# A change to a kernel

A Trainium2 kernel in raw Bass. Each change is traced through the code before it is run; then its result is given, and at the end why.

## The inputs

From the reference program:

~~~python
kernel_name = 'mk_gnn_preln_d2_gnn_r8_20d13c'
~~~

The reference program's inputs, by name, type and shape:

~~~text
x: float32 [1250, 512]
src: int32 [20000]
dst: int32 [20000]
L0_gnn_norm1_g: float32 [512]
L0_gnn_norm1_b: float32 [512]
L0_gnn_norm2_g: float32 [512]
L0_gnn_norm2_b: float32 [512]
L0_gnn_W_conv: float32 [512, 512]
L0_gnn_b_conv: float32 [512]
L0_gnn_Wq: float32 [512, 512]
L0_gnn_Wk: float32 [512, 512]
L0_gnn_Wv: float32 [512, 512]
L0_gnn_Wo: float32 [512, 512]
L0_gnn_proj: float32 [256, 64]
L1_gnn_eps: float32 []
L1_gnn_W1: float32 [512, 1024]
L1_gnn_b1: float32 [1024]
L1_gnn_g1: float32 [1024]
L1_gnn_be1: float32 [1024]
L1_gnn_W2: float32 [1024, 512]
L1_gnn_b2: float32 [512]
L1_gnn_g2: float32 [512]
L1_gnn_be2: float32 [512]
~~~

## The kernel

This version passes the check below. Parts that the changes do not touch are left out, as marked.

~~~python
from contextlib import ExitStack
import concourse.bass as bass
from concourse import mybir
F32 = mybir.dt.float32
F32R = mybir.dt.float32r
F16 = mybir.dt.float16
F8 = mybir.dt.float8e4
I32 = mybir.dt.int32
U8 = mybir.dt.uint8
ALU = mybir.AluOpType
ACT = mybir.ActivationFunctionType
AX = mybir.AxisListType
P = 128
KIB = 1024
N, D, HID, E = 1250, 512, 1024, 20000
HEADS, DH, M, MAXN = 8, 64, 256, 256
LN_EPS = BN_EPS = 1e-5
KEPS = 1e-6
T = 10
L = N // T
FB = D // P
HB = HID // P
CH = 125
NCH = E // CH
G = 8
Q = 4
W = 50
NW = N // W
CODES = T * W
BIG = 16
COLS = [(0, 450), (450, 400), (850, 400)]
NC = len(COLS)
Y_TILES = [(0, 1), (1, 2), (2, 4), (4, 6), (6, 8), (8, 10)]
Y_PIECES = [(a * L, b * L) for a, b in Y_TILES]
Y_OF = [next(j for j, (a, b) in enumerate(Y_TILES) if a <= i < b) for i in range(T)]
WIN_SHIFT, WIN_MUL = 16, 1311
TILE_SHIFT, TILE_MUL = 17, 1049
assert all(d * WIN_MUL >> WIN_SHIFT == d // W and d * TILE_MUL >> TILE_SHIFT == d // L for d in range(N))
assert NCH == 160 and L * T == N and W * NW == N and CODES <= 512 and BIG * CH <= 2048
PARAMS = [("n1g", FB), ("n1b", FB), ("n2g", FB), ("n2b", FB), ("bc", FB),
          ("b1", HB), ("g1", HB), ("be1", HB), ("b2", FB), ("g2", FB), ("be2", FB)]
NPAR = sum(n for _, n in PARAMS)
# ... lines 43 to 45 left out
SLOTS = [s.split() for s in (
# ... lines 47 to 49 left out
STATS_AT = 6
assert len(SLOTS) == NW + 1
CONV_REST = ("C10 C20 C30 A01 A11 A21 A31 D2 A02 A12 A22 A32 C01 C11 C21 C31 C02 C12 C22 C32").split()
A_ORDER = [f"A{f}{c}" for c in range(NC) for f in range(FB)]
A1_FIRST = [(f, c) for f in (0, 1) for c in range(NC)]
A1_REST = [(f, c) for c in range(NC) for f in (2, 3)]
PAIR_BANKS = {f"UK{g}": (2, 3) for g in range(4)} | {f"{u}{g}": (4, 5) for g in range(4) for u in ("UQ", "QT")}
LONE_BANKS = {"K0": 2, "K1": 3, "Q0": 4, "Q1": 5, "TA0": 4, "TA1": 5, "WO0": 2, "WO1": 3, "C00": 4}
LONE_BANKS |= {name: 7 for name in ("hT1", "PT", "hT4", "N1", "N0", "hT9", "V0", "V1", "SPAN", "A00", "A10", "A20", "A30")}
REST_BANKS = (5, 6, 7, 2, 3, 4, 5, 6, 7, 0, 1, 2, 3, 4, 5, 6, 7, 0, 1, 2)
assert len(REST_BANKS) == len(CONV_REST)
def plan_banks():
    place, used = {}, [0] * 8
    def take(name, bank):
        place[name] = (bank, used[bank])
        used[bank] += 1
    take("codes", 2)
    take("ranges", 3)
    for slot in SLOTS:
        for name in slot:
            if name in PAIR_BANKS:
                for bank in PAIR_BANKS[name]:
                    take(f"{name}.{bank % 2}", bank)
            elif name != "WC":
                take(name, LONE_BANKS.get(name, 6))
    for name, bank in zip(CONV_REST, REST_BANKS):
        take(name, bank)
    for n, (f, c) in enumerate(A1_FIRST):
        take(f"B{f}{c}", n)
    for i in range(T):
        take(f"x{i}", 6)
        take(f"g{i}", 7)
    for n, (f, c) in enumerate(A1_REST):
        take(f"B{f}{c}", n)
    n = 6
    for b in range(HB):
        for c in range(NC):
            take(f"Z{b}{c}", n % 8)
            n += 1
    n = 0
    for f in range(FB):
        for c in range(NC):
            take(f"U{f}{c}", n % 6)
            n += 1
        for j in range(3):
            take(f"out{f}{j}", 6 + (3 * f + j) % 2)
    return place
PLACE = plan_banks()
W1_AT = (3, 7)
OUT_TILES = [(0, 4), (4, 8), (8, 10)]
class Own:
    def __init__(self, eng, sem):
        self.eng, self.sem, self.n = eng, sem, 0
    def mark(self, ins):
        self.n += 1
        ins.then_inc(self.sem, 1)
        return self.n
    def after(self, n):
        self.eng.wait_ge(self.sem, n)
    def step(self, ins):
        self.after(self.mark(ins))
def gnn_kernel(nc, x, src, dst, params, eps, w_conv, wq, wk, wv, wo, proj, w1, w2, out):
    with ExitStack() as ctx:
        sems = {}
        def sem(name):
            if name not in sems:
                sems[name] = ctx.enter_context(nc.semaphore(name))
            return sems[name]
        def place(name, shape, dt, kib):
            pad = nc.sbuf_tensor(name + "_at", [P, int(kib * KIB)], U8)
            pad.__enter__()
            it = nc.sbuf_tensor(name, shape, dt)
            t = it.__enter__()
            it.__exit__(None, None, None)
            pad.__exit__(None, None, None)
            return t
        iota_code = place("iota_code", [P, CODES], F16, 0.25)
        iota_lane = place("iota_lane", [P, P, G], F16, 1.25)
        ones16 = place("ones16", [P, P], F16, 3.25)
# ... lines 129 to 134 left out
        minus_half = place("minus_half", [P, T], F32, 6.53125)
        win_of_lane = place("win_of_lane", [NW, 1], F32, 6.59375)
        eps1 = place("eps1", [P, 1], F32, 6.625)
        eps_col = place("eps_col", [P, 1], F32, 6.65625)
# ... lines 139 to 148 left out
        mv_f = place("mv_f", [P, HB, 2], F32, 86.84375)
        mv_row = place("mv_row", [L, T, 2], F32, 86.90625)
        bn_tmp = place("bn_tmp", [P, 2, HB], F32, 87)
        bn_s = place("bn_s", [P, HB], F32, 87.09375)
        bn_t = place("bn_t", [P, HB], F32, 87.125)
        ln_tmp = place("ln_tmp", [L, 2, T], F32, 87.15625)
        var_eps = place("var_eps", [P, HB], F32, 7.65625)
# ... lines 156 to 164 left out
        AT = place("AT", [L, T, N], F16, 8)
# ... lines 166 to 169 left out
        hT = place("hT", [P, FB, N], F32, 65)
        ring = place("ring", [CH, 2, G, CODES], F16, 112.75)
        S = place("S", [CH, 2, P, G], F16, 128.5)
# ... lines 173 to 179 left out
        HR = T
        hring = place("hring", [L, HR, D], F32, 182.25)
        x_in = [place(f"x_in{n}", [L, 2, D], F32, at) for n, at in enumerate((174.25, 178.25, 32.5, 36.5, 40.5))]
        def x_tile(i):
            return x_in[i // 2][:, i % 2, :]
# ... lines 185 to 208 left out
        x1 = place("x1", [L, T, D], F32, 154)
# ... lines 210 to 222 left out
        banks = [ctx.enter_context(nc.psum_tensor(f"bank{i}", [P, 512], F32)) for i in range(8)]
        full = [sem(f"full{i}") for i in range(8)]
        free = [sem(f"free{i}") for i in range(8)]
        def open_group(eng, name):
            bank, turn = PLACE[name]
            if turn:
                eng.wait_ge(free[bank], turn)
            return banks[bank]
        def close_group(ins, name):
            ins.then_inc(full[PLACE[name][0]], 1)
        def read_group(eng, name):
            bank, turn = PLACE[name]
            eng.wait_ge(full[bank], turn + 1)
            return banks[bank]
        def free_group(ins, name):
            ins.then_inc(free[PLACE[name][0]], 1)
        def heads_of(name):
            g = int(name[2])
            return 2 * g, 2 * g + 1
        def pcol(name, k=0, n=1):
            return par[:, PAR0[name] + k:PAR0[name] + k + n]
        x_t = x.rearrange("(t l) d -> t l d", l=L)
        out_t = out.rearrange("(t l) d -> l t d", l=L)
        dst_t, src_t = (a.rearrange("(c e) -> c e", e=CH) for a in (dst, src))
        def w_t(w):
            return w.rearrange("(k p) n -> p k n", p=P)
        def load_x(eng, pair):
            i = 2 * pair
            eng.dma_start(x_in[pair][:], x_t[i:i + 2].rearrange("t l d -> l t d"))\
               .then_inc(sem(f"d_x{pair}"), 16)
        NCONST = 14
        block = ctx.enter_context(nc.Block())
        @block.sync
        def _(sp):
            for a, d in enumerate((dst_t, src_t)):
                sp.dma_start(edge[:, a, 0, :], d[0:P, :]).then_inc(sem("d_edge"), 16)
            sp.wait_ge(sem("s_epad"), 1)
            for a, d in enumerate((dst_t, src_t)):
                sp.dma_start(edge[0:NCH - P, a, 1, :], d[P:NCH, :]).then_inc(sem("d_edge"), 16)
            load_x(sp, 0)
            load_x(sp, 1)
            sp.dma_start(wB[:], w_t(wk)).then_inc(sem("d_wB"), 16)
            load_x(sp, 2)
            sp.dma_start(wA[:], w_t(wq)).then_inc(sem("d_wA"), 16)
            load_x(sp, 3)
            load_x(sp, 4)
            sp.wait_ge(full[PLACE["K1"][0]], PLACE["K1"][1] + 1)
            sp.dma_start(wB[:], w_t(wv)).then_inc(sem("d_wB"), 16)
            sp.wait_ge(full[PLACE["Q1"][0]], PLACE["Q1"][1] + 1)
            sp.dma_start(wA[:], w_t(wo)).then_inc(sem("d_wA"), 16)
            sp.wait_ge(full[PLACE["V1"][0]], PLACE["V1"][1] + 1)
            sp.dma_start(wB[:], w_t(w_conv)).then_inc(sem("d_wB"), 16)
            sp.wait_ge(full[PLACE["WO1"][0]], PLACE["WO1"][1] + 1)
            sp.wait_ge(sem("s_wc"), 1)
            for half in range(2):
                sp.dma_start(x1[:, 5 * half:5 * half + 5, :],
                             x_t[5 * half:5 * half + 5].rearrange("t l d -> l t d")).then_inc(sem(f"d_x1{half}"), 16)
            sp.wait_ge(full[PLACE["C32"][0]], PLACE["C32"][1] + 1)
            sp.dma_start(w1_s[:], w_t(w1)[:, 0:2, :]).then_inc(sem("d_w1"), 16)
            sp.wait_ge(sem("s_w1"), 1)
            sp.dma_start(w1_s[:], w_t(w1)[:, 2:4, :]).then_inc(sem("d_w1"), 16)
            sp.wait_ge(sem("s_w1"), 2)
            for f in range(FB):
                if f == 1:
                    sp.wait_ge(sem("s_x1h"), T)
                    sp.wait_ge(sem("s_hlb"), T)
                    sp.wait_ge(full[PLACE["g9"][0]], PLACE["g9"][1] + 1)
                if f == 2:
                    sp.wait_ge(full[PLACE["Z72"][0]], PLACE["Z72"][1] + 1)
                sp.dma_start(w2_s[f][:], w_t(w2)[:, :, f * P:(f + 1) * P]).then_inc(sem(f"d_w2{f}"), 16)
            for f in range(FB):
                for j, (t0, t1) in enumerate(OUT_TILES):
                    sp.wait_ge(sem("s_out"), 3 * f + j + 1)
                    sp.dma_start(out_t[:, t0:t1, f * P:(f + 1) * P], x1[:, t0:t1, f * P:(f + 1) * P])\
                      .then_inc(sem("d_out"), 16)
            sp.wait_ge(sem("d_out"), 16 * FB * len(OUT_TILES))
        @block.gpsimd
        def _(pool):
# ... lines 301 to 306 left out
            pool.iota(win_of_lane[:], [[0, 1]], base=0, channel_multiplier=1,
                      allow_small_or_imprecise_dtypes=True).then_inc(c, 1)
            pool.iota(chunk_down[:], [[-1, NCH]], base=NCH, channel_multiplier=0,
                      allow_small_or_imprecise_dtypes=True).then_inc(c, 1)
            pool.iota(chunk_up[:], [[1, NCH]], base=1, channel_multiplier=0,
                      allow_small_or_imprecise_dtypes=True).then_inc(c, 1)
            pool.iota(iota_lane[:], [[1, P], [0, G]], base=0, channel_multiplier=0,
                      allow_small_or_imprecise_dtypes=True).then_inc(c, 1)
            pool.iota(iota_code[:], [[1, CODES]], base=0, channel_multiplier=0,
                      allow_small_or_imprecise_dtypes=True).then_inc(c, 1)
            pool.memset(code[:, NCH:], -1e6).then_inc(c, 1)
            pool.memset(slo[:, NCH:], -1.0).then_inc(c, 1)
            pool.memset(minus_half[:], -0.5).then_inc(c, 1)
            pool.memset(ones16[:], 1.0).then_inc(c, 1)
            pool.memset(zeros16[:], 0.0).then_inc(c, 1)
            pool.memset(half2[:], 0.0).then_inc(c, 1)
            pool.wait_ge(c, NCONST - 2)
            pool.memset(half2[0:DH, 0:1], 0.5).then_inc(c, 1)
            pool.wait_ge(c, NCONST - 1)
            pool.memset(half2[DH:P, 1:2], 0.5).then_inc(c, 1)
            pool.wait_ge(c, NCONST)
            pool.memset(vaug[:, :, :, DH:], 1.0).then_inc(sem("s_vones"), 1)
            def row_scales(i, n, done):
                s, b = ln_s[:, i:i + n], ln_b[:, i:i + n]
                own.step(pool.tensor_tensor(s, ln_tmp[:, 0, i:i + n], minus_half[0:L, 0:n], ALU.pow))
                pool.tensor_tensor(b, ln_tmp[:, 1, i:i + n], s, ALU.mult).then_inc(done, 1)
            def batch_scales(k, n, g, b, done):
                s, t = bn_s[:, k:k + n], bn_t[:, k:k + n]
                own.step(pool.tensor_tensor(bn_tmp[:, 1, k:k + n], var_eps[:, k:k + n], minus_half[:, 0:n], ALU.pow))
                own.step(pool.tensor_tensor(s, bn_tmp[:, 1, k:k + n], g, ALU.mult))
                own.step(pool.tensor_tensor(bn_tmp[:, 0, k:k + n], mv_f[:, k:k + n, 0], s, ALU.mult))
                pool.tensor_tensor(t, b, bn_tmp[:, 0, k:k + n], ALU.subtract).then_inc(done, 1)
            def low_rows(i):
                pool.wait_ge(sem("s_hh"), i + 1)
                pool.tensor_tensor(hl[:, i, :], hring[:, i % HR, :], hh[:, i, :], ALU.subtract)\
                    .then_inc(sem("s_hl"), 1)
# ... lines 343 to 351 left out
            def low_conv(name):
                f, ci = int(name[1]), int(name[2])
                n = A_ORDER.index(name)
                pool.wait_ge(sem("s_agh"), n + 1)
                pool.tensor_tensor(conv_lo[ci][:, f, :], convf[:, n % 4, 0:COLS[ci][1]],
                                   conv_hi[ci][:, f, :].bitcast(F32), ALU.subtract).then_inc(sem("s_agl"), 1)
            for t, slot in enumerate(SLOTS):
# ... lines 359 to 361 left out
                for name in slot:
# ... lines 363 to 368 left out
                    if name[:2] == "MX":
                        for h in heads_of(name):
                            pool.wait_ge(sem("s_ek"), h + 1)
                            pool.tensor_scalar(kf[:, h % 4], kf[:, h % 4], 1.0 / 16, KEPS, ALU.mult, ALU.add)\
                                .then_inc(sem("s_kf"), 1)
                    if name[:2] == "UQ":
                        for h in heads_of(name):
                            pool.wait_ge(sem("s_eq"), h + 1)
                            pool.tensor_scalar(qf[:, h % 2], qf[:, h % 2], 1.0 / 16, KEPS, ALU.mult, ALU.add)\
                                .then_inc(sem("s_qf"), 1)
            for name in CONV_REST:
                if name[0] == "A":
                    low_conv(name)
            pool.wait_ge(sem("s_mv2"), 1)
            batch_scales(0, FB, pcol("n2g", 0, FB), pcol("n2b", 0, FB), sem("s_bn2"))
            def add_rows(i):
                pool.wait_ge(sem("s_hb"), i + 1)
                pool.wait_ge(sem("s_hhb"), i + 1)
                pool.tensor_tensor(x1[:, i, :], x1[:, i, :], hring1[:, i % 3, :], ALU.add).then_inc(sem("s_x1h"), 1)
            for i in range(T):
                pool.wait_ge(sem("s_mvb"), i + 1)
                row_scales(i, 1, sem("s_rsb"))
                if i:
                    add_rows(i - 1)
            add_rows(T - 1)
            n = 0
            def low_agg1(order):
                nonlocal n
                for f, ci in order:
                    c0, w = COLS[ci]
                    pool.wait_ge(sem("s_agh1"), n + 1)
                    pool.tensor_tensor(agg_lo[:, f, c0:c0 + w], aggf[:, n % 4, 0:w],
                                       agg_hi[:, f, c0:c0 + w].bitcast(F32), ALU.subtract)\
                        .then_inc(sem("s_agl1"), 1)
                    n += 1
            low_agg1(A1_FIRST)
            low_agg1(A1_REST)
            def low_z(b):
                pool.wait_ge(sem("s_ah"), b + 1)
                pool.tensor_tensor(a_lo[:, b, :], zr[:, b % 2, :], a_hi[:, b, :].bitcast(F32), ALU.subtract)\
                    .then_inc(sem("s_al"), 1)
            for b in range(HB):
                pool.wait_ge(sem("s_mvz"), b + 1)
                batch_scales(b, 1, pcol("g1", b), pcol("be1", b), sem("s_bnz"))
                if b < HB - 1:
                    low_z(b)
            for f in range(FB):
                pool.wait_ge(sem("s_mvu"), f + 1)
                batch_scales(f, 1, pcol("g2", f), pcol("be2", f), sem("s_bnu"))
        @block.scalar
        def _(act):
            act.wait_ge(sem("s_const"), NCONST)
            act.activation(tables[:], half2[:, 0:1], ACT.Copy)
            act.dma_start(par_r[:], params).then_inc(sem("d_par"), 16)
            for a in range(2):
                act.dma_start(proj_d[:, :, a * DH:(a + 1) * DH], proj.rearrange("(a p) d -> p a d", p=P))\
                   .then_inc(sem("d_par"), 16)
            act.dma_start(eps_col[:], eps.broadcast_to([P, 1])).then_inc(sem("d_par"), 16)
            def copy(o, i, scale=1.0):
                return act.activation(o, i, ACT.Copy, scale=scale)
            def rows_T(i):
                ps = read_group(act, f"hT{i}")
                free_group(copy(hT[:, :, i * L:(i + 1) * L],
                                ps[:, 0:FB * L].rearrange("p (f l) -> p f l", f=FB)), f"hT{i}")
            def rows_high(i):
                act.activation(hh[:, i, :], x_tile(i), ACT.Relu,
                               bias=ln_b[:, i:i + 1], scale=ln_s[:, i:i + 1]).then_inc(sem("s_hh"), 1)
            def rows(i):
                act.wait_ge(sem(f"d_x{i // 2}"), 16)
                act.wait_ge(sem("s_rs"), i // 2 + 1)
                act.activation(hring[:, i % HR, :], x_tile(i), ACT.Relu,
                               bias=ln_b[:, i:i + 1], scale=ln_s[:, i:i + 1]).then_inc(sem("s_h"), 1)
            SCALE = float(DH) ** -0.25
# ... lines 442 to 505 left out
            def high_conv(name):
                f, ci = int(name[1]), int(name[2])
                n = A_ORDER.index(name)
                act.wait_ge(sem("s_agf"), n + 1)
                copy(conv_hi[ci][:, f, :], convf[:, n % 4, 0:COLS[ci][1]]).then_inc(sem("s_agh"), 1)
# ... lines 511 to 523 left out
            for t in range(len(SLOTS)):
                for name in SLOTS[t] if t else ():
                    if name[0] == "A":
                        high_conv(name)
                    elif name == "WC":
                        act.wait_ge(sem("d_wB"), 48)
                        act.wait_ge(full[PLACE["O3"][0]], PLACE["O3"][1] + 1)
                        copy(wc_hi[:], wB[:]).then_inc(sem("s_wch"), 1)
                    else:
                        attention(name)
                if t < NW:
                    act.wait_ge(sem("s_win"), t + 1)
                    copy(AT[:, :, t * W:(t + 1) * W],
                         banks[t % 2][0:L, 0:CODES].rearrange("p (a b) -> p a b", a=T)).then_inc(sem("s_at"), 1)
            for name in CONV_REST:
                if name[0] == "A":
                    high_conv(name)
            act.wait_ge(sem("s_bn2"), 1)
            for y0, y1 in Y_PIECES:
                for f in (0, 1):
                    y = hT[:, f, y0:y1]
                    act.activation(y, y, ACT.Identity, bias=bn_t[:, f:f + 1], scale=bn_s[:, f:f + 1])\
                       .then_inc(sem("s_yna"), 1)
            def rows_T1(i):
                ps = read_group(act, f"g{i}")
                free_group(copy(hT[:, :, i * L:(i + 1) * L],
                                ps[:, 0:FB * L].rearrange("p (f l) -> p f l", f=FB)), f"g{i}")
            for i in range(T):
                act.wait_ge(sem("s_rsb"), i + 1)
# ... lines 553 to 568 left out
            def high_agg1(order):
                nonlocal n
                for f, ci in order:
                    c0, w = COLS[ci]
                    act.wait_ge(sem("s_agf1"), n + 1)
                    copy(agg_hi[:, f, c0:c0 + w], aggf[:, n % 4, 0:w]).then_inc(sem("s_agh1"), 1)
                    n += 1
            high_agg1(A1_FIRST)
            high_agg1(A1_REST)
            def z_out(b, ci):
                c0, w = COLS[ci]
                if ci == 0 and b >= 2:
                    act.wait_ge(sem("s_al"), b - 1)
                ps = read_group(act, f"Z{b}{ci}")
                ins = act.activation(zr[:, b % 2, c0:c0 + w], ps[:, 0:w], ACT.Identity, bias=pcol("b1", b))
                free_group(ins, f"Z{b}{ci}")
            def z_norm(b):
                act.wait_ge(sem("s_bnz"), b + 1)
                for c0, w in [(0, N)] if b < HB - 1 else COLS:
                    z = zr[:, b % 2, c0:c0 + w]
                    act.activation(z, z, ACT.Relu, bias=bn_t[:, b:b + 1], scale=bn_s[:, b:b + 1])\
                       .then_inc(sem("s_a"), 1)
            def w2_high(f):
                act.wait_ge(sem(f"d_w2{f}"), 16)
                if f == 1:
                    act.wait_ge(full[PLACE["Z72"][0]], PLACE["Z72"][1] + 1)
                copy(w2_hi[f][:], w2_s[f][:]).then_inc(sem("s_w2h"), 1)
# ... lines 596 to 605 left out
            def u_out(f, ci):
                c0, w = COLS[ci]
                ps = read_group(act, f"U{f}{ci}")
                ins = act.activation(ur[:, f % 2, c0:c0 + w], ps[:, 0:w], ACT.Identity, bias=pcol("b2", f))
                free_group(ins, f"U{f}{ci}")
            def u_norm(f):
                act.wait_ge(sem("s_bnu"), f + 1)
                if f >= 2:
                    act.wait_ge(full[PLACE[f"out{f - 2}2"][0]], PLACE[f"out{f - 2}2"][1] + 1)
                for j, (t0, t1) in enumerate(OUT_TILES):
                    if f == FB - 1 and j == 1:
                        continue
                    act.activation(orr[:, f % 2, t0 * L:t1 * L], ur[:, f % 2, t0 * L:t1 * L], ACT.Relu,
                                   bias=bn_t[:, f:f + 1], scale=bn_s[:, f:f + 1]).then_inc(sem(f"s_o{j}"), 1)
            for f in range(FB):
                u_out(f, 0)
# ... lines 622 to 630 left out
        def _(dve):
# ... lines 632 to 643 left out
            def row_terms(i):
                dve.tensor_scalar(ln_tmp[:, 0, i:i + 1], mv_row[:, i, 1:2], LN_EPS, None, ALU.add)
                return dve.tensor_scalar(ln_tmp[:, 1, i:i + 1], mv_row[:, i, 0:1], -1.0, None, ALU.mult)
            def row_stats(i):
                dve.wait_ge(sem(f"d_x{i // 2}"), 16)
                own.step(dve.bn_stats(st_row[:, i % 2, :], x_tile(i)))
                own.step(dve.bn_aggr(mv_row[:, i, :], st_row[:, i % 2, :]))
                ins = row_terms(i)
                if i % 2:
                    ins.then_inc(sem("s_mv"), 1)
# ... lines 654 to 664 left out
            free_group(ins, "ranges")
            dve.wait_ge(free[PLACE["ranges"][0]], PLACE["ranges"][1] + 1)
            own.step(dve.tensor_tensor(sel[:, 0, :], sel[:, 1, :], chunk_down[:], ALU.mult))
            own.step(dve.tensor_tensor(sel[:, 1, :], sel[:, 1, :], chunk_up[:], ALU.mult))
# ... lines 669 to 676 left out
            def lanes(slot, c):
                a = slo[:, bass.ds(c, G)].unsqueeze(1).broadcast_to([CH, P, G])
                dve.tensor_tensor(S[:, slot], iota_lane[0:CH], a, ALU.is_equal)
            def one_hots(slot, t, c, done):
                for j in range(G):
                    ins = dve.tensor_scalar(ring[:, slot, j, :], iota_code[0:CH], code[:, bass.ds(c + j, 1)],
                                            float(-CODES * t), ALU.subtract, ALU.is_equal)
                    if j % Q == Q - 1:
                        ins.then_inc(done, 1)
            dve.wait_ge(free[PLACE["codes"][0]], PLACE["codes"][1] + 1)
            def span():
                ps = read_group(dve, "SPAN")
                free_group(dve.tensor_reduce(most[:], ps[0:1, 0:NW], AX.X, ALU.max), "SPAN")
            def attention(name):
                if name == "SPAN":
                    span()
                elif name[0] == "N":
                    ps = read_group(dve, name)
                    free_group(dve.tensor_copy(diag[:, int(name[1])], ps[:, 0:16].rearrange("p (h n) -> p h n", h=HEADS)), name)
                    dve.wait_ge(free[PLACE[name][0]], PLACE[name][1] + 1)
                elif name[:2] == "UK":
                    for j, h in enumerate(heads_of(name)):
# ... lines 699 to 702 left out
                elif name[:2] == "MX":
# ... lines 704 to 708 left out
                    dve.scalar_tensor_tensor(nbk[:, 2 * g:2 * g + 2, :], diag[:, 1, 2 * g:2 * g + 2, :], -1.0,
                                             kmaxall[:, 2 * g:2 * g + 2].unsqueeze(2).broadcast_to([P, 2, 2]),
                                             ALU.mult, ALU.subtract).then_inc(sem("s_nbk"), 1)
                elif name[:2] == "UQ":
                    for j, h in enumerate(heads_of(name)):
                        ps = read_group(dve, f"{name}.{j}")
                        own.step(dve.tensor_reduce(qmax[:, h, :], ps[:].rearrange("p (n m) -> p n m", n=2), AX.X, ALU.max))
                        dve.scalar_tensor_tensor(nbq[:, h, :], diag[:, 0, h, :], -1.0, qmax[:, h, :],
                                                 ALU.mult, ALU.subtract).then_inc(sem("s_nbq"), 1)
                elif name[0] == "O":
                    g = int(name[1])
# ... lines 720 to 749 left out
            def feature_stats(f, ci, ap):
                return dve.bn_stats(st_f[:, f, ci, :], ap)
            def feature_moments(f):
                return dve.bn_aggr(mv_f[:, f, :], st_f[:, f].rearrange("p c s -> p (c s)"))
            def feature_terms(f, n):
                return dve.tensor_scalar(var_eps[:, f:f + n], mv_f[:, f:f + n, 1], BN_EPS, None, ALU.add)
            made = dve.alloc_register("groups_made")
# ... lines 757 to 762 left out
            def low_counts(t):
                if t == 1:
                    dve.wait_ge(sem("s_atlo0"), 1)
                with dve.If_lt(big_r, span_r):
                    if t < 1:
                        dve.wait_ge(sem("s_atlo0"), 1)
                    dve.wait_ge(sem("s_at"), t + 1)
                    dve.tensor_tensor(ATlo[:, :, t * W:(t + 1) * W],
                                      banks[t % 2][0:L, 0:CODES].rearrange("p (a b) -> p a b", a=T),
                                      AT[:, :, t * W:(t + 1) * W], ALU.subtract, saturate=False)\
                       .then_inc(sem(f"s_lo{t % 2}"), 1)
                with dve.Else():
                    dve.sem_inc(sem(f"s_lo{t % 2}"), 1)
            def first_chunks(t):
                dve.load([lo_r, hi_r], ranges[t:t + 1, :])
                lo = dve.snap(lo_r, min_val=0, max_val=NCH - 1)
                if t >= 2:
                    dve.wait_ge(sem("s_win"), t - 1)
                lanes(t % 2, lo)
                one_hots(t % 2, t, lo, sem("s_hot"))
                dve.reg_add(made, made, 1)
            def further_chunks(t):
                dve.reg_add(rest_r, lo_r, G)
                with dve.If_lt(rest_r, hi_r):
                    with dve.Fori(dve.snap(rest_r, min_val=G, max_val=NCH), dve.snap(hi_r, min_val=1, max_val=NCH), G) as i:
                        dve.wait_ge(sem("s_grp"), dve.snap(made, min_val=1, max_val=1 << 20))
                        lanes(t % 2, i)
                        one_hots(t % 2, t, i, sem("s_hotx"))
                        dve.reg_add(made, made, 1)
                dve.end_ifs()
            def scale_agg(name):
                f, ci = int(name[1]), int(name[2])
                c0, w = COLS[ci]
                n = A_ORDER.index(name)
                ps = read_group(dve, name)
                if n == 0:
                    dve.wait_ge(sem("s_bn1"), 1)
                if n % FB == 0:
                    own.after(n_deg[0])
                if n >= 2:
                    dve.wait_ge(sem("s_agf"), n - 1)
                own.step(dve.scalar_tensor_tensor(tmpr[:, n % 2, 0:w], ps[:, 0:w], bn_s[:, f:f + 1],
                                                  rdb[:, c0:c0 + w], ALU.mult, ALU.mult))
                if n >= 4:
                    dve.wait_ge(sem("s_agl"), n - 3)
                dve.scalar_tensor_tensor(convf[:, n % 4, 0:w], indb[:, c0:c0 + w], bn_t[:, f:f + 1],
                                         tmpr[:, n % 2, 0:w], ALU.mult, ALU.add).then_inc(sem("s_agf"), 1)
                dve.sem_inc(free[PLACE[name][0]], 1)
            def conv_rows(name):
                f, ci = int(name[1]), int(name[2])
                c0, w = COLS[ci]
                ps = read_group(dve, name)
                ins = dve.scalar_tensor_tensor(hT[:, f, c0:c0 + w], ps[:, 0:w], neg_bc[:, f:f + 1],
                                               hT[:, f, c0:c0 + w], ALU.max, ALU.add)
                free_group(ins, name)
                dve.wait_ge(free[PLACE[name][0]], PLACE[name][1] + 1)
                own.mark(feature_stats(f, ci, hT[:, f, c0:c0 + w]))
                if ci == NC - 1:
                    own.after(own.n)
                    own.mark(feature_moments(f))
            def piece(name):
                if name[0] == "A":
                    scale_agg(name)
                elif name[0] == "C":
                    conv_rows(name)
                else:
                    attention(name)
            first_chunks(0)
            for t in range(NW):
# ... lines 832 to 843 left out
                for n in range(3 * (t - STATS_AT), 3 * (t - STATS_AT) + 3):
# ... lines 845 to 847 left out
                    if n == 0:
                        for i in range(T):
                            dve.wait_ge(free[PLACE[f"hT{i}"][0]], PLACE[f"hT{i}"][1] + 1)
                    c0, w = COLS[ci]
                    own.mark(feature_stats(f, ci, hT[:, f, c0:c0 + w]))
                if t == STATS_AT + 4:
                    own.after(own.n)
                    for f in range(FB):
                        own.mark(feature_moments(f))
                    own.after(own.n)
                    feature_terms(0, FB).then_inc(sem("s_mv1"), 1)
                for name in SLOTS[t]:
                    piece(name)
            low_counts(NW - 1)
            for name in SLOTS[NW] + CONV_REST:
                piece(name)
            own.after(own.n)
            feature_terms(0, FB).then_inc(sem("s_mv2"), 1)
            dve.wait_ge(sem("s_bn2"), 1)
            for y0, y1 in Y_PIECES:
                for f in (2, 3):
                    y = hT[:, f, y0:y1]
                    dve.tensor_scalar(y, y, bn_s[:, f:f + 1], bn_t[:, f:f + 1], ALU.mult, ALU.add)\
                       .then_inc(sem("s_ynd"), 1)
            def low_rows(i):
                dve.wait_ge(sem("s_hb"), i + 1)
                dve.wait_ge(sem("s_hhb"), i + 1)
                dve.tensor_tensor(hl[:, i, :], hring1[:, i % 3, :], hh[:, i, :], ALU.subtract)\
                   .then_inc(sem("s_hlb"), 1)
            dve.wait_ge(sem("d_par"), 64)
            own.mark(dve.tensor_scalar(eps1[:], eps_col[:], 1.0, None, ALU.add))
            for i in range(T):
                if i % 5 == 0:
                    dve.wait_ge(sem(f"d_x1{i // 5}"), 16)
                ps = read_group(dve, f"x{i}")
                ins = dve.tensor_tensor(x1[:, i, :], ps[0:L, :], x1[:, i, :], ALU.add)
                free_group(ins, f"x{i}")
                dve.wait_ge(free[6], PLACE[f"x{i}"][1] + 1)
                own.step(dve.bn_stats(st_row[:, i % 2, :], x1[:, i, :]))
                own.step(dve.bn_aggr(mv_row[:, i, :], st_row[:, i % 2, :]))
                row_terms(i).then_inc(sem("s_mvb"), 1)
                if i >= 2:
                    low_rows(i - 2)
                if i - 2 in W1_AT:
                    half = W1_AT.index(i - 2)
                    dve.wait_ge(sem("s_w1h"), half + 1)
                    dve.tensor_tensor(w1_lo[:, 2 * half:2 * half + 2, :], w1_s[:],
                                      w1_hi[:, 2 * half:2 * half + 2, :].bitcast(F32), ALU.subtract)\
                       .then_inc(sem("s_w1"), 1)
            low_rows(T - 2)
            low_rows(T - 1)
            own.after(own.n)
            for k, (f, ci) in enumerate(A1_FIRST + A1_REST):
                c0, w = COLS[ci]
                if k == 0:
                    dve.wait_ge(free[7], PLACE["g9"][1] + 1)
                ps = read_group(dve, f"B{f}{ci}")
                if k >= 4:
                    dve.wait_ge(sem("s_agl1"), k - 3)
                ins = dve.scalar_tensor_tensor(aggf[:, k % 4, 0:w], hT[:, f, c0:c0 + w], eps1[:, 0:1],
                                               ps[:, 0:w], ALU.mult, ALU.add).then_inc(sem("s_agf1"), 1)
                dve.wait_ge(sem("s_agf1"), k + 1)
                dve.sem_inc(free[PLACE[f"B{f}{ci}"][0]], 1)
            def z_stats(b, ci):
                c0, w = COLS[ci]
                bank, turn = PLACE[f"Z{b}{ci}"]
                dve.wait_ge(free[bank], turn + 1)
                own.mark(feature_stats(b, ci, zr[:, b % 2, c0:c0 + w]))
            def z_high(b):
                dve.wait_ge(sem("s_a"), b + 1)
                dve.tensor_copy(a_hi[:, b, :], zr[:, b % 2, :]).then_inc(sem("s_ah"), 1)
            def w2_low(f):
                dve.wait_ge(sem("s_w2h"), f + 1)
                dve.tensor_tensor(w2_lo[f][:], w2_s[f][:], w2_hi[f][:].bitcast(F32), ALU.subtract)\
                   .then_inc(sem("s_w2"), 1)
            for b in range(HB):
# ... lines 924 to 931 left out
                own.step(feature_moments(b))
                feature_terms(b, 1).then_inc(sem("s_mvz"), 1)
            for ci, (c0, w) in enumerate(COLS):
                dve.wait_ge(sem("s_a"), HB + ci)
# ... lines 936 to 941 left out
            def out_add(f, pieces):
                for j in pieces:
                    t0, t1 = OUT_TILES[j]
                    ps = read_group(dve, f"out{f}{j}")
                    o = x1[:, t0:t1, f * P:(f + 1) * P]
                    u = ps[0:L, 0:(t1 - t0) * P].rearrange("p (t d) -> p t d", d=P)
                    own.step(dve.scalar_tensor_tensor(o, u, 0.0, o, ALU.max, ALU.add))
                    dve.sem_inc(free[PLACE[f"out{f}{j}"][0]], 1)
                    dve.sem_inc(sem("s_out"), 1)
            for f in range(FB):
                for ci in range(NC):
                    c0, w = COLS[ci]
                    bank, turn = PLACE[f"U{f}{ci}"]
                    dve.wait_ge(free[bank], turn + 1)
                    own.mark(feature_stats(f, ci, ur[:, f % 2, c0:c0 + w]))
                    if f and ci:
                        out_add(f - 1, ((0, 1), (2,))[ci - 1])
                own.after(own.n)
                own.step(feature_moments(f))
                feature_terms(f, 1).then_inc(sem("s_mvu"), 1)
                if f == 0:
                    w2_low(2)
                    w2_low(3)
            f, (t0, t1) = FB - 1, OUT_TILES[1]
            dve.wait_ge(sem("s_bnu"), FB)
            dve.wait_ge(full[PLACE[f"out{f - 2}2"][0]], PLACE[f"out{f - 2}2"][1] + 1)
            dve.tensor_scalar(orr[:, f % 2, t0 * L:t1 * L], ur[:, f % 2, t0 * L:t1 * L], bn_s[:, f:f + 1],
                              bn_t[:, f:f + 1], ALU.mult, ALU.add).then_inc(sem("s_o1"), 1)
            out_add(f, range(3))
        @block.tensor
        def _(pe):
            def mm(o, l, r, start, stop):
                return pe.matmul(o, l, r, start=start, stop=stop, skip_group_check=True)
            pe.wait_ge(sem("s_const"), NCONST)
            pe.wait_ge(sem("s_prep"), 1)
            rest = NCH - P
            ps = open_group(pe, "codes")
            for a, k in enumerate((1, 2)):
                pe.transpose(ps[0:CH, a * NCH:a * NCH + P], code_r[:, k, 0, :], ident[:])
# ... lines 981 to 989 left out
            def turn_rows(i, rows, slots, h_done, name):
                pe.wait_ge(sem(h_done), i + 1)
                ps = open_group(pe, name)
                for f in range(FB):
                    ins = pe.transpose(ps[:, f * L:(f + 1) * L], rows[:, i % slots, f * P:(f + 1) * P], ident[0:L, 0:L])
                close_group(ins, name)
            def split3(ps, w, wts, acts, ks):
                (w_hi, w_lo), (x_hi, x_lo) = wts, acts
                n = 0
                for k in ks:
                    for a, b in ((w_hi, x_hi), (w_hi, x_lo), (w_lo, x_hi)):
                        ins = mm(ps[:, 0:w], a(k), b(k), n == 0, n == 3 * len(ks) - 1)
                        n += 1
                return ins
            def aggregate(kind, blocks, ci):
                c0, w = COLS[ci]
                groups = []
                for f in blocks:
                    ps, fs = open_group(pe, f"{kind}{f}{ci}"), slice(f * P, (f + 1) * P)
                    groups.append((ps[:, 0:w],
                                   [(h[:, k, fs], AT[:, k, c0:c0 + w]) for k in range(T) for h in (hh, hl)],
                                   [(h[:, k, fs], ATlo[:, k, c0:c0 + w]) for k in range(T) for h in (hh, hl)]))
                for f, ins in zip(blocks, accumulate(groups)):
                    close_group(ins, f"{kind}{f}{ci}")
            hT_ready = [False]
            def released(name):
                bank, turn = PLACE[name]
                pe.wait_ge(free[bank], turn + 1)
            def low_done(windows):
                pe.wait_ge(sem("s_lo0"), (windows + 1) // 2)
                pe.wait_ge(sem("s_lo1"), windows // 2)
            def attention(name):
# ... lines 1022 to 1053 left out
                if name == "PT":
                    pe.wait_ge(sem("d_par"), 64)
                    ps = open_group(pe, name)
                    for a in range(2):
# ... lines 1058 to 1182 left out
            def count(ps, t, j, start, stop):
                return mm(ps[:, 0:CODES], S[:, t % 2, :, j], ring[:, t % 2, j, :], start, stop)
            for t in range(NW):
# ... lines 1186 to 1199 left out
                with pe.If_lt(rest_r, hi_r):
                    count(ps, t, G - 1, False, False).then_inc(sem("s_grp"), 1)
                    with pe.Fori(pe.snap(rest_r, min_val=G, max_val=NCH), pe.snap(hi_r, min_val=1, max_val=NCH), G):
# ... lines 1203 to 1207 left out
                        ins.then_inc(sem("s_grp"), 1)
                    mm(ps[:, 0:1], ones16[0:CH, :], zeros16[0:CH, 0:1], False, True).then_inc(sem("s_win"), 1)
                with pe.Else():
                    pe.sem_inc(sem("s_grp"), 1)
                    count(ps, t, G - 1, False, True).then_inc(sem("s_win"), 1)
                pe.end_ifs()
            for name in SLOTS[NW] + CONV_REST:
                attention(name)
            def agg1_rows(k):
                pe.wait_ge(sem("s_hlb"), k + 1)
                for f, ci in A1_FIRST:
                    c0, w = COLS[ci]
                    name = f"B{f}{ci}"
                    ps = open_group(pe, name) if k == 0 else banks[PLACE[name][0]]
                    fs = slice(f * P, (f + 1) * P)
                    mm(ps[:, 0:w], hh[:, k, fs], AT[:, k, c0:c0 + w], k == 0, False)
                    ins = mm(ps[:, 0:w], hl[:, k, fs], AT[:, k, c0:c0 + w], False, k == T - 1)
                    if k == T - 1:
                        close_group(ins, name)
            def agg1_extra():
                pe.wait_ge(sem("s_hlb"), T)
                with pe.If_lt(big_r, most_r):
                    for f, ci in A1_FIRST:
                        c0, w = COLS[ci]
                        fs = slice(f * P, (f + 1) * P)
                        for k in range(T):
                            for h in (hh, hl):
                                mm(banks[PLACE[f"B{f}{ci}"][0]][:, 0:w], h[:, k, fs], ATlo[:, k, c0:c0 + w], False, False)
                pe.end_ifs()
            for i in range(T):
                pe.wait_ge(sem("s_yna"), 2 * (Y_OF[i] + 1))
                pe.wait_ge(sem("s_ynd"), 2 * (Y_OF[i] + 1))
                ps = open_group(pe, f"x{i}")
                for f in range(FB):
                    ins = pe.transpose(ps[0:L, f * P:(f + 1) * P], hT[:, f, i * L:(i + 1) * L], ident[:])
                close_group(ins, f"x{i}")
                if i >= 2:
                    turn_rows(i - 2, hring1, 3, "s_hb", f"g{i - 2}")
                if i >= 3:
                    agg1_rows(i - 3)
            for i in (T - 2, T - 1):
                turn_rows(i, hring1, 3, "s_hb", f"g{i}")
                agg1_rows(i - 1)
            agg1_extra()
            agg1_rows(T - 1)
            for ci in range(NC):
# ... lines 1254 to 1265 left out
            def out_rows(f, pieces):
                for j in pieces:
                    t0, t1 = OUT_TILES[j]
                    pe.wait_ge(sem(f"s_o{j}"), f + 1)
                    ps = open_group(pe, f"out{f}{j}")
                    for i in range(t0, t1):
                        ins = pe.transpose(ps[0:L, (i - t0) * P:(i - t0 + 1) * P],
                                           orr[:, f % 2, i * L:(i + 1) * L], ident[:])
                    close_group(ins, f"out{f}{j}")
# ... lines 1275 to 1299 left out
def kernel(**inputs):
# ... lines 1301 to 1304 left out
    def get(name):
        return _np.ascontiguousarray(inputs[name])
# ... lines 1307 to 1317 left out
    args = {k: nc.dram_tensor(k, a.shape, _mybir.dt.from_np(a.dtype), kind="ExternalInput").ap()
            for k, a in arrays.items()}
    o = nc.dram_tensor("out", (N, D), _mybir.dt.float32, kind="ExternalOutput").ap()
# ... lines 1321 to 1324 left out
~~~

## The check

Each version is built for the chip and then run in the instruction-level simulator with its race detector on. The run must end, and the outputs must be finite and agree with the reference within bounds. A version can fail by a data race, a semaphore race, a deadlock, NaN or inf, wrong values, a read of memory that it has not written, or a refusal by the build. The simulator fills memory that was never written with NaN and refuses most reads of bytes that still belong to an earlier tile.

## Change 1, to the kernel above

~~~diff
--- before.py
+++ after.py
@@ -76,8 +76,11 @@
         take(name, bank)
     for n, (f, c) in enumerate(A1_FIRST):
         take(f"B{f}{c}", n)
+    take("x0", 6)
+    take("x1", 7)
     for i in range(T):
-        take(f"x{i}", 6)
+        if i >= 2:
+            take(f"x{i}", 6)
         take(f"g{i}", 7)
     for n, (f, c) in enumerate(A1_REST):
         take(f"B{f}{c}", n)
@@ -330,6 +333,8 @@
                 s, b = ln_s[:, i:i + n], ln_b[:, i:i + n]
                 own.step(pool.tensor_tensor(s, ln_tmp[:, 0, i:i + n], minus_half[0:L, 0:n], ALU.pow))
                 pool.tensor_tensor(b, ln_tmp[:, 1, i:i + n], s, ALU.mult).then_inc(done, 1)
+            def inverse_root(k, done):
+                pool.tensor_tensor(bn_tmp[:, 1, k:k + 1], var_eps[:, k:k + 1], minus_half[:, 0:1], ALU.pow).then_inc(done, 1)
             def batch_scales(k, n, g, b, done):
                 s, t = bn_s[:, k:k + n], bn_t[:, k:k + n]
                 own.step(pool.tensor_tensor(bn_tmp[:, 1, k:k + n], var_eps[:, k:k + n], minus_half[:, 0:n], ALU.pow))
@@ -379,8 +384,11 @@
             for name in CONV_REST:
                 if name[0] == "A":
                     low_conv(name)
-            pool.wait_ge(sem("s_mv2"), 1)
-            batch_scales(0, FB, pcol("n2g", 0, FB), pcol("n2b", 0, FB), sem("s_bn2"))
+            for f in range(FB - 1):
+                pool.wait_ge(sem("s_mv2"), f + 1)
+                batch_scales(f, 1, pcol("n2g", f), pcol("n2b", f), sem("s_bn2"))
+            pool.wait_ge(sem("s_mv2"), FB)
+            inverse_root(FB - 1, sem("s_root2"))
             def add_rows(i):
                 pool.wait_ge(sem("s_hb"), i + 1)
                 pool.wait_ge(sem("s_hhb"), i + 1)
@@ -388,8 +396,9 @@
             for i in range(T):
                 pool.wait_ge(sem("s_mvb"), i + 1)
                 row_scales(i, 1, sem("s_rsb"))
-                if i:
-                    add_rows(i - 1)
+                if i >= 2:
+                    add_rows(i - 2)
+            add_rows(T - 2)
             add_rows(T - 1)
             n = 0
             def low_agg1(order):
@@ -412,9 +421,11 @@
                 batch_scales(b, 1, pcol("g1", b), pcol("be1", b), sem("s_bnz"))
                 if b < HB - 1:
                     low_z(b)
-            for f in range(FB):
+            for f in range(FB - 1):
                 pool.wait_ge(sem("s_mvu"), f + 1)
                 batch_scales(f, 1, pcol("g2", f), pcol("be2", f), sem("s_bnu"))
+            pool.wait_ge(sem("s_mvu"), FB)
+            inverse_root(FB - 1, sem("s_rootu"))
         @block.scalar
         def _(act):
             act.wait_ge(sem("s_const"), NCONST)
@@ -538,9 +549,9 @@
             for name in CONV_REST:
                 if name[0] == "A":
                     high_conv(name)
-            act.wait_ge(sem("s_bn2"), 1)
-            for y0, y1 in Y_PIECES:
-                for f in (0, 1):
+            for f in range(FB):
+                act.wait_ge(sem("s_bn2"), f + 1)
+                for y0, y1 in ([(0, N)], [(0, N)], [(0, L), (L, N)], Y_PIECES[1:])[f]:
                     y = hT[:, f, y0:y1]
                     act.activation(y, y, ACT.Identity, bias=bn_t[:, f:f + 1], scale=bn_s[:, f:f + 1])\
                        .then_inc(sem("s_yna"), 1)
@@ -819,7 +830,8 @@
                 own.mark(feature_stats(f, ci, hT[:, f, c0:c0 + w]))
                 if ci == NC - 1:
                     own.after(own.n)
-                    own.mark(feature_moments(f))
+                    own.step(feature_moments(f))
+                    feature_terms(f, 1).then_inc(sem("s_mv2"), 1)
             def piece(name):
                 if name[0] == "A":
                     scale_agg(name)
@@ -861,40 +873,41 @@
             low_counts(NW - 1)
             for name in SLOTS[NW] + CONV_REST:
                 piece(name)
-            own.after(own.n)
-            feature_terms(0, FB).then_inc(sem("s_mv2"), 1)
-            dve.wait_ge(sem("s_bn2"), 1)
-            for y0, y1 in Y_PIECES:
-                for f in (2, 3):
-                    y = hT[:, f, y0:y1]
-                    dve.tensor_scalar(y, y, bn_s[:, f:f + 1], bn_t[:, f:f + 1], ALU.mult, ALU.add)\
-                       .then_inc(sem("s_ynd"), 1)
+            def last_scales(k, g, b, root, done):
+                own.mark(dve.scalar_tensor_tensor(bn_tmp[:, 0, k:k + 1], mv_f[:, k, 0:1], -1.0, g, ALU.mult, ALU.mult))
+                dve.wait_ge(root, 1)
+                own.step(dve.tensor_tensor(bn_s[:, k:k + 1], bn_tmp[:, 1, k:k + 1], g, ALU.mult))
+                own.step(dve.scalar_tensor_tensor(bn_t[:, k:k + 1], bn_tmp[:, 1, k:k + 1], bn_tmp[:, 0, k:k + 1], b,
+                                                  ALU.mult, ALU.add))
+                dve.sem_inc(done, 1)
+            dve.wait_ge(sem("d_par"), 64)
+            own.mark(dve.tensor_scalar(eps1[:], eps_col[:], 1.0, None, ALU.add))
+            k, y = FB - 1, hT[:, FB - 1, 0:L]
+            last_scales(k, pcol("n2g", k), pcol("n2b", k), sem("s_root2"), sem("s_bn2"))
+            dve.tensor_scalar(y, y, bn_s[:, k:k + 1], bn_t[:, k:k + 1], ALU.mult, ALU.add).then_inc(sem("s_ynd"), 1)
             def low_rows(i):
                 dve.wait_ge(sem("s_hb"), i + 1)
                 dve.wait_ge(sem("s_hhb"), i + 1)
                 dve.tensor_tensor(hl[:, i, :], hring1[:, i % 3, :], hh[:, i, :], ALU.subtract)\
                    .then_inc(sem("s_hlb"), 1)
-            dve.wait_ge(sem("d_par"), 64)
-            own.mark(dve.tensor_scalar(eps1[:], eps_col[:], 1.0, None, ALU.add))
             for i in range(T):
                 if i % 5 == 0:
                     dve.wait_ge(sem(f"d_x1{i // 5}"), 16)
                 ps = read_group(dve, f"x{i}")
                 ins = dve.tensor_tensor(x1[:, i, :], ps[0:L, :], x1[:, i, :], ALU.add)
                 free_group(ins, f"x{i}")
-                dve.wait_ge(free[6], PLACE[f"x{i}"][1] + 1)
+                dve.wait_ge(free[PLACE[f"x{i}"][0]], PLACE[f"x{i}"][1] + 1)
                 own.step(dve.bn_stats(st_row[:, i % 2, :], x1[:, i, :]))
                 own.step(dve.bn_aggr(mv_row[:, i, :], st_row[:, i % 2, :]))
                 row_terms(i).then_inc(sem("s_mvb"), 1)
-                if i >= 2:
-                    low_rows(i - 2)
+                if i:
+                    low_rows(i - 1)
                 if i - 2 in W1_AT:
                     half = W1_AT.index(i - 2)
                     dve.wait_ge(sem("s_w1h"), half + 1)
                     dve.tensor_tensor(w1_lo[:, 2 * half:2 * half + 2, :], w1_s[:],
                                       w1_hi[:, 2 * half:2 * half + 2, :].bitcast(F32), ALU.subtract)\
                        .then_inc(sem("s_w1"), 1)
-            low_rows(T - 2)
             low_rows(T - 1)
             own.after(own.n)
             for k, (f, ci) in enumerate(A1_FIRST + A1_REST):
@@ -959,11 +972,12 @@
                 own.after(own.n)
                 own.step(feature_moments(f))
                 feature_terms(f, 1).then_inc(sem("s_mvu"), 1)
+                if f == FB - 1:
+                    last_scales(f, pcol("g2", f), pcol("be2", f), sem("s_rootu"), sem("s_bnu"))
                 if f == 0:
                     w2_low(2)
                     w2_low(3)
             f, (t0, t1) = FB - 1, OUT_TILES[1]
-            dve.wait_ge(sem("s_bnu"), FB)
             dve.wait_ge(full[PLACE[f"out{f - 2}2"][0]], PLACE[f"out{f - 2}2"][1] + 1)
             dve.tensor_scalar(orr[:, f % 2, t0 * L:t1 * L], ur[:, f % 2, t0 * L:t1 * L], bn_s[:, f:f + 1],
                               bn_t[:, f:f + 1], ALU.mult, ALU.add).then_inc(sem("s_o1"), 1)
@@ -1234,13 +1248,24 @@
                             for h in (hh, hl):
                                 mm(banks[PLACE[f"B{f}{ci}"][0]][:, 0:w], h[:, k, fs], ATlo[:, k, c0:c0 + w], False, False)
                 pe.end_ifs()
+            def y_done(i, f):
+                if f == FB - 1 and i == 0:
+                    pe.wait_ge(sem("s_ynd"), 1)
+                else:
+                    pe.wait_ge(sem("s_yna"), (1, 2, 3 if i == 0 else 4, 4 + Y_OF[i])[f])
+            def keep_busy(n):
+                ps = open_group(pe, "B02")
+                for _ in range(n):
+                    mm(ps[:, 0:COLS[0][1]], ones16[0:L, :], AT[:, 0, 0:COLS[0][1]], True, True)
+            keep_busy(18)
             for i in range(T):
-                pe.wait_ge(sem("s_yna"), 2 * (Y_OF[i] + 1))
-                pe.wait_ge(sem("s_ynd"), 2 * (Y_OF[i] + 1))
                 ps = open_group(pe, f"x{i}")
                 for f in range(FB):
+                    y_done(i, f)
                     ins = pe.transpose(ps[0:L, f * P:(f + 1) * P], hT[:, f, i * L:(i + 1) * L], ident[:])
                 close_group(ins, f"x{i}")
+                if i < 3:
+                    keep_busy(6)
                 if i >= 2:
                     turn_rows(i - 2, hring1, 3, "s_hb", f"g{i - 2}")
                 if i >= 3:
~~~

### Trace

1. The diff, in order.
 - `plan_banks`: `x0` stays in bank 6, `x1` moves to bank 7 ahead of `g0`, and `x2`..`x9` stay in bank 6.
 - Pool: new `inverse_root`. bn2 runs per block for f=0..2 plus a root for f=3 (`s_root2`). `add_rows` lags by two. The u phase gets the same split (`s_rootu`).
 - ACT: normalises all four blocks of `hT`, waiting on `s_bn2` f+1 and counting in `s_yna`.
 - DVE: `conv_rows` emits `s_mv2` per block; `last_scales` writes `bn_tmp`, `bn_s`, `bn_t` column 3; one `hT` piece counts in `s_ynd`; `low_rows` runs one row earlier; the wait for the freed bank goes by name; the `s_bnu` wait is gone.
 - PE: `y_done` per block, and `keep_busy` writes bank 2.

2. Banks. `A1_FIRST` takes banks 0..5. Call bank 7's count before this r: `x1` has turn r, `g0` r+1, `g9` r+10. PE issues x0, x1, x2, g0, x3, g1. Opening `g0` waits `free[7]` >= r+1, which is DVE's release of `x1`. Could ACT's read of `g0` be met by `x1`? It waits `full[7]` >= r+2, and PE supplies that only after `x1` is released. In bank 6, x0 has turn s and x2 has s+1, released by DVE's read of x0. DVE's own wait is now `free[PLACE[f"x{i}"][0]]`, so x1 waits on bank 7. The k==0 wait takes its turn from `PLACE["g9"]` and follows the shift.

3. `s_mv2`. `CONV_REST` ends C02 C12 C22 C32, so blocks finish in the order 0,1,2,3. Each does `own.after(own.n)`, `own.step(feature_moments(f))`, then `feature_terms(f, 1)` with an increment. Values 1..4 match Pool's waits. Does Pool overwrite `bn_s[:, 0]` or `bn_t[:, 0]` while `scale_agg` still reads it? Every A precedes C01 on DVE, and Pool has passed `low_conv` for the last A: `s_agh` 12 implies `s_agf` 12. The reads are over. `var_eps` column f was last read by Pool's bn1 work, ahead of the `s_bn1` that DVE waited for.

4. ACT now starts on block 0 while DVE may work on C12. It touches `hT[:, 0, :]`; DVE touches `hT[:, 1..3]`. Statistics of block 0 completed before `s_mv2` reached 1. The slices are disjoint, and each block's `s_bn2` follows its own statistics.

5. Counts of `s_yna`: f=0 gives 1, f=1 gives 2, f=2 gives 3 for columns 0:125 and 4 for 125:1250. For f=3, `Y_PIECES[1:]` has five pieces, giving 5..9. PE at i=0 waits 1, 2, 3 and `s_ynd` 1. At i=1 it waits 1, 2, 4, 5; piece 5 is columns 125:250. At i=5, `Y_OF` is 3, value 7, columns 500:750. At i=9 the value is 9, columns 1000:1250. All agree. DVE writes only 0:125 of block 3, which ACT skips.

6. `last_scales`. The first instruction writes `-mean*g` into `bn_tmp[:, 0, 3]`. `bn_tmp[:, 1, 3]` is read after `wait_ge(root, 1)`, Pool's completion increment. `own.step` on `bn_s` waits for a count that includes the earlier mark, so `bn_tmp[:, 0, 3]` is ready for the next instruction. The result is root*(-mean*g)+b, equal to the former b-mean*s. The step before `sem_inc` makes `bn_t` visible. Operands are [P,1] fp32 in SBUF, legal on VectorE. The `y` instruction reads both scales after these steps.

7. Two engines now increment `s_bn2`. Could DVE's increment meet ACT's wait for 3? DVE's increment follows `s_root2`, which Pool's `inverse_root` raises after the instruction carrying Pool's third `s_bn2` increment. Does Pool finish these in order? The Trainium skill's GPSIMD reference warns that successive Pool instructions form no barrier between the cores. However, each core starts N+1 only after its share of N, and completion needs all eight cores, so N+1's completion follows N's. Each core handles its own partitions. The wait for 4 needs every increment. `s_bnu` has the same form.

8. The removed `s_bnu` wait on DVE. Column 3 of `bn_s` and `bn_t` is now written by DVE itself with steps, so the later `tensor_scalar` needs no semaphore. Is the overwrite of column 3 ordered after `z_norm(3)`? DVE's `s_a` waits in the z phase cover it. Pool's z-phase write of `bn_tmp[:, 1, 3]` and its earlier reads precede `s_bnz`, and so those same `s_a` waits.

9. Row pipeline, a deadlock question. DVE at row i produces `s_mvb` i+1, then `low_rows(i - 1)` waits for ACT's row i-1. Pool's `row_scales(i - 1)` needs only `s_mvb` i, already given. Slot (i-1)%3 was held by row i-4; its `add_rows` ran before `row_scales(i - 1)` and its `low_rows` ran at DVE row i-3. PE's `turn_rows(i - 4)` precedes x(i-1). At i=5: ACT row 4 reuses slot 1, Pool has issued `add_rows(1)`, DVE did `low_rows(1)` at i=2, and PE issued g1 before x4. If ACT must first copy g(i-2), PE issues it right after x(i), which DVE has already read. The ACT loop is partly left out, but even its `s_rsb` wait leaves row i-3's Pool add issued before row i's scales. The tail runs `add_rows(8)`, `add_rows(9)`, so `s_x1h` reaches 10 for the sync wait; `s_hlb` also reaches 10.

10. `W1_AT`: at i=5 and i=9 DVE waits `s_w1h` 1 and 2 after `low_rows(4)` and `low_rows(8)`. The increments lie in left-out ACT lines. The DVE moves do not withhold `s_w1` 1, needed for the second load, until row 9.

11. `keep_busy`. `B02` is n=2, bank 2. Opening waits for the release of C32, the bank's prior user, since `REST_BANKS` ends in 2. It never closes, so `full[2]` is unchanged. Does its junk enter B02? The last call is at i=2; `agg1_rows(0)` at i=3 writes bank 2 with start=True over the same 450 columns. The Trainium skill's PSUM page says `first_mm` clears the bits over the bank and overwrites, and PE writes land in issue order. Operands are [125,128] and [125,450] fp16, within one bank. AT ends at 8 KiB+25000 bytes, below 32.5 KiB, and remains in use for agg1. `ones16` spans 3.25 to 3.5 KiB; no printed placement covers it, though lines 129 to 134 and others are left out.

12. `eps1` moved ahead of the first `last_scales` call with its `d_par` wait and mark. It is read only after `own.after(own.n)`. New columns and two semaphores add no SBUF.

13. Nothing found fails. The riskiest new accesses are `keep_busy` into B02's bank, closed by the start flag at k == 0, and the shared `s_bn2`, closed by `dve.wait_ge(root, 1)`. The forecast is a pass; the residual risk sits in left-out ACT and placement lines.

Verdict before the run: it passes the check (chance of passing: 84 in 100).

### Result

The version passed the check. It also gave the right result on a Trainium2 chip.

## Why change 1 passed

A near version deadlocked:

~~~text
DeadlockException: Deadlock detected!
simulate(): machine quiescent with 20 timeline(s) still parked — deadlock:
  core 0 I-275: parked on SemWait { wait: SyncWait { sync_type: semaphore, id: 158, ant_name: Some("s_mvb"), wait_mode: sem_ge_imm, wait_value: Some(2), wait_reg: None }, receive_overhead_ns: 35 }
  core 0 I-5235: parked on SemWait { wait: SyncWait { sync_type: semaphore, id: 107, ant_name: Some("full7"), wait_mode: sem_ge_imm, wait_value: Some(18), wait_reg: None }, receive_overhead_ns: 7 }
[cut]
~~~

From that version to this one:

~~~diff
--- before.py
+++ after.py
@@ -77,6 +77,9 @@
     for n, (f, c) in enumerate(A1_FIRST):
         take(f"B{f}{c}", n)
+    take("x0", 6)
+    take("x1", 7)
     for i in range(T):
-        take(f"x{i}", 7 if i == 1 else 6)
+        if i >= 2:
+            take(f"x{i}", 6)
         take(f"g{i}", 7)
     for n, (f, c) in enumerate(A1_REST):
~~~

The fragile place is the turn order in bank 7. PE issues x0, x1, x2, then g0, because `turn_rows(i - 2, ...)` starts at i=2. `plan_banks` must therefore give `x1` an earlier turn than `g0`, and `take("x1", 7)` ahead of the loop does so.

Bank 7 has 16 earlier users: 13 names in `LONE_BANKS` (each assumed once in the partly printed `SLOTS`) and three sevens in `REST_BANKS`. Here `x1` is turn 16 and `g0` turn 17.

In the near version, `take(f"x{i}", 7 if i == 1 else 6)` ran after `g0` had been taken, so `g0` was 16 and `x1` 17. PE's `open_group` for `x1` then waits for `free[7]` at 17, which only the release of `g0` brings, and PE issues `g0` later in the same queue. The message fits: `full7` at 18 is likely DVE's `read_group` for `x1`, and `s_mvb` at 2 likely Pool waiting for row 1's statistics. PE's own wait is not in the printed part.

The rule comes from the code: a bank's turns must follow PE's issue order.

The trace in hindsight. Step 2 decided it: it set PE's order x0, x1, x2, g0 against the turns r and r+1. The near run confirms that this order matters, with r = 16, although step 13 ranked `keep_busy` and `s_bn2` as riskier.

Step 11 is false in "over the same 450 columns": B02 has ci=2, so `agg1_rows(0)` writes 400 columns, while `keep_busy` writes 450. Columns 400 to 449 keep junk, but DVE reads only `ps[:, 0:w]` with w=400, and the start flag clears the whole bank's bits.

Steps 9 and 10 rested partly on left-out ACT lines, and step 11's `ones16` placement on left-out placements. The pass settles those doubts for the checker, and the chip run gave the right result.

To carry over. When a change moves a group to another PSUM bank whose turns are numbered in a planning list, compare the list's order in that bank with the order in which the TensorE code opens the groups, especially where one stage lags another by two iterations.
